# A change to a kernel

A Trainium2 kernel in raw Bass. Each change is traced through the code before it is run; then its result is given, and at the end why.

## The inputs

From the reference program:

~~~python
kernel_name = 'mk_prb_d1_jaxref_r4_4d53b1'
_drawn_inputs = setup_inputs
def setup_inputs(seed: int=0):
    np.random.seed(seed)
    _w = jnp.asarray
    def _L0_attn_setup():
        import jax, jax.numpy as jnp
        import numpy as np
        DECAY_CONSTANT = 1.0
        def _build_decay_matrices(weight, decay_value, S, dtype):
            i = jnp.arange(S)[:, None]
            j = jnp.arange(S)[None, :]
            mask = j >= i
            e = jnp.where(mask, (j - i).astype(dtype), jnp.asarray(0.0, dtype))
            dv0 = jnp.clip(decay_value[0, 0], 0.9, 1.0).astype(dtype)
            dv1 = jnp.clip(decay_value[1, 0], 0.9, 1.0).astype(dtype)
            w0 = weight[0].astype(dtype)
            w1 = weight[1].astype(dtype)
            Wr = jnp.where(mask, w0[:, None] * (dv0 ** e / DECAY_CONSTANT), jnp.asarray(0.0, dtype))
            Wc = jnp.where(mask, w1[None, :] * dv1 ** (e / DECAY_CONSTANT), jnp.asarray(0.0, dtype))
            return (Wr, Wc)
        key = jax.random.key(seed)
        kx, kw = jax.random.split(key)
        B, E, S = (4, 512, 512)
        x = jax.random.normal(kx, (B, E, S), dtype=jnp.float32)
        weight = jax.random.normal(kw, (2, S), dtype=jnp.float32)
        bias = jnp.zeros((S,), dtype=jnp.float32)
        decay_value = jnp.ones((2, 1), dtype=jnp.float32)
        return {'x': x, 'weight': weight, 'bias': bias, 'decay_value': decay_value}
    _L0_attn_in = _L0_attn_setup()
    def _L0_ffn_setup():
        import jax, jax.numpy as jnp
        import numpy as np
        E = 8
        TOP_K = 2
        D = 512
        M = 1792
        B, S = (2, 512)
        key = jax.random.key(seed)
        kx, kg, k1, k2, k3 = jax.random.split(key, 5)
        x = jax.random.normal(kx, (B, S, D), dtype=jnp.float32)
        gate_w = jax.random.normal(kg, (D, E), dtype=jnp.float32) / np.sqrt(D)
        w1 = jax.random.normal(k1, (E, D, M), dtype=jnp.float32) / np.sqrt(D)
        w2 = jax.random.normal(k2, (E, M, D), dtype=jnp.float32) / np.sqrt(M)
        w3 = jax.random.normal(k3, (E, D, M), dtype=jnp.float32) / np.sqrt(D)
        return {'x': x, 'gate_w': gate_w, 'w1': w1, 'w2': w2, 'w3': w3}
    _L0_ffn_in = _L0_ffn_setup()
    _d = {'L0_attn_x': _L0_attn_in['x'], 'L0_attn_weight': _L0_attn_in['weight'], 'L0_attn_bias': _L0_attn_in['bias'], 'L0_attn_decay_value': _L0_attn_in['decay_value'], 'L0_ffn_gate_w': _L0_ffn_in['gate_w'], 'L0_ffn_w1': _L0_ffn_in['w1'], 'L0_ffn_w2': _L0_ffn_in['w2'], 'L0_ffn_w3': _L0_ffn_in['w3']}
    _x0 = _d['L0_attn_x']
    _d['L0_attn_x'] = jax.random.normal(jax.random.fold_in(jax.random.key(seed), 1), (2, 1024, 512), dtype=_x0.dtype)
    del _x0
    return _d
def setup_inputs(seed=0):
    import zlib
    import numpy as np
    out = dict(_drawn_inputs(seed))
    spreads = {'L0_attn_bias': (0.0, 0.289), 'L0_attn_decay_value': (1.0, 0.2)}
    factors = {}
    for name, (base, spread) in spreads.items():
        noise = np.random.default_rng([zlib.crc32(name.encode()), seed]).standard_normal(out[name].shape)
        drawn = base * np.exp(spread * noise) if base else spread * noise
        out[name] = jnp.asarray(drawn.astype(out[name].dtype))
    for name, factor in factors.items():
        out[name] = (out[name] * factor).astype(out[name].dtype)
    return out
~~~

## The kernel

This version passes the check below. Parts that the changes do not touch are left out, as marked.

~~~python
from contextlib import ExitStack
import concourse.bass as bass
from concourse import mybir
F32 = mybir.dt.float32
F32R = mybir.dt.float32r
I32 = mybir.dt.int32
U32 = mybir.dt.uint32
ALU = mybir.AluOpType
ACT = mybir.ActivationFunctionType
AX_X = mybir.AxisListType.X
ds = bass.ds
# ... lines 12 to 20 stand in the diff
    return [next(d for d in range(1, n + 1) if bufs[(c - d) % n] == bufs[c]) for c in range(n)]
def decay_moe_kernel(nc, x, weight, bias, decay_value, gate_w, w1, w2, w3, out):
    B, S, D = x.shape
    T = B * S
    E, _, M = w1.shape
    NT = T // P
    DC = D // P
    MC = M // len(RAW_BUF)
    NCH = M // MC
    MP = MC // P
    SLOTS = TPS * P
    NS = (TOP_K * T + E * (SLOTS - 1)) // SLOTS
    NST = NS + 1
    NTAB = NST * TPS
# ... lines 35 to 55 stand in the diff
    out_tiles = out[0:T, :].rearrange("(g q p) d -> g p q d", p=P, q=G)
    xn_dram = nc.dram_tensor("xn_rows", (T + P, D), F32).ap()
    xn_tiles = xn_dram[0:T, :].rearrange("(t p) d -> t p d", p=P)
    ctx = ExitStack()
    with ctx:
        ctx.enter_context(nc.allow_non_contiguous_dma(reason="small vectors"))
        at = [nc.sbuf_base + (-nc.sbuf_base) % 64]
        def place(name, shape, dt, offset=None):
            size = 4
            for n in shape[1:]:
                size *= n
            if offset is None:
                offset = at[0]
# ... lines 69 to 76 stand in the diff
            w2_at.append(at[0])
            w2_hi.append(place(f"w2_hi{b}", [P, W2E], F32R))
            w2_lo.append(place(f"w2_lo{b}", [P, W2E], F32R))
        o = w2_at[1]
        power = [place(f"power{k}", [P, D], F32, o + 4 * D * k) for k in range(2)]
        w1_row = place("w1_row", [P, D], F32, o + 8 * D)
# ... lines 83 to 89 stand in the diff
        silu, g, gT_hi, gT_lo, y = [], [], [], [], []
        for j in range(2):
            silu.append(place(f"silu{j}", [P, MC], F32, o)); o += 4 * MC
        for j in range(TPS):
            g.append(place(f"g{j}", [P, MC], F32, o)); o += 4 * MC
        for j in range(TPS):
            gT_hi.append(place(f"gT_hi{j}", [P, MP, P], F32R, o)); o += 4 * MC
            gT_lo.append(place(f"gT_lo{j}", [P, MP, P], F32R, o)); o += 4 * MC
        for j in range(TPS):
            y.append(place(f"y{j}", [P, D], F32, o)); o += 4 * D
        assert o <= x_at + 4 * NT * D
        xg = [place(f"x_rows{j}", [P, D], F32) for j in range(TPS)]
        xT_at = at[0]
# ... lines 103 to 115 stand in the diff
        rev = place("rev", [P, E], F32)
        sb_iota = place("sb_iota", [P, NST], F32)
        spare = place("spare", [P, 1], F32)
        dv = place("dv", [P, 2], F32)
        w0_col = place("w0_col", [P, DC], F32)
        gate = place("gate", [P, DC, E], F32)
# ... lines 122 to 142 left out
        id_f = [place(f"id_f{n}", [P, NTAB], F32) for n in range(3)]
        ids = place("ids", [P, NTAB], U32)
        gather_ids = place("gather_ids", [P, TPS], U32)
        scatter_ids = place("scatter_ids", [P, TPS], U32)
        assert at[0] <= nc.sbuf_usable_end, (at[0], nc.sbuf_usable_end)
# ... lines 148 to 155 stand in the diff
        table_ps = out_ps[3][:, 0:2 * NTAB]
        def sem(name):
            return ctx.enter_context(nc.semaphore(name))
        x_loaded = [sem(f"x_loaded{n}") for n in range(NG)]
        small_loaded = sem("small_loaded")
        consts_ready = sem("consts_ready")
# ... lines 162 to 166 left out
        xn_stored = [sem(f"xn_stored{q}") for q in range(G)]
# ... lines 168 to 171 left out
        decay_added = sem("decay_added")
# ... lines 173 to 178 left out
        prefix_full = sem("prefix_full")
        tab_ready = sem("tab_ready")
# ... lines 181 to 184 left out
        hi13_done = sem("hi13_done")
        hi2_done = sem("hi2_done")
        lo13_done = sem("lo13_done")
        lo2_done = sem("lo2_done")
        chunk_used = sem("chunk_used")
        ids_copied = sem("ids_copied")
        gathered = [sem(f"gathered{j}") for j in range(TPS)]
        xT_full = sem("xT_full")
        xT_hi_done = sem("xT_hi_done")
        xT_ready = sem("xT_ready")
        ab_full = sem("ab_full")
        silu_ready = sem("silu_ready")
        g_ready = sem("g_ready")
        gT_full = sem("gT_full")
        gT_hi_done = sem("gT_hi_done")
        gT_ready = sem("gT_ready")
        out_full = sem("out_full")
        y_ready = sem("y_ready")
        y_added = sem("y_added")
        NT_ROW, EXPERT_ROW = 0, 1
        def tiles_of(eng, s):
            return eng.value_load(tab[0:1, NT_ROW, ds(s, 1)], min_val=0, max_val=TPS)
        def expert_of(eng, s):
            return eng.value_load(tab[0:1, EXPERT_ROW, ds(s, 1)], min_val=0, max_val=E - 1)
        def for_tiles(eng, nt, body, between=None):
            for j in reversed(range(TPS)):
                if j:
                    with eng.If(nt > j):
                        body(j)
                else:
                    body(j)
                if between:
                    between(TPS - 1 - j)
        def bc(ap, shape):
            return ap.to_broadcast(shape)
        block = ctx.enter_context(nc.Block())
        @block.sync
        def _(sp):
            for n in range(NG):
                sp.dma_start(xs[:, n * G:(n + 1) * G, :], x_tiles[n]).then_inc(x_loaded[n], 16)
            with sp.Fori(0, NG) as i:
                for q in range(G):
                    sp.wait_ge(xn_ready, i * G + q + 1)
                    sp.dma_start(xn_tiles[ds(i * G + q, 1)].rearrange("a p d -> (a p) d"),
                                 xn[q][:, :]).then_inc(xn_stored[q], 16)
            with sp.Fori(0, NG) as i:
                sp.wait_ge(base_ready, (i + 1) * G)
                sp.dma_start(out_tiles[ds(i, 1)].rearrange("a p q d -> (a p) q d"),
                             xs[:, ds(i * G, G), :]).then_inc(base_stored, 16)
            sp.wait_ge(tab_ready, 1)
            def load_chunk(expert, c, buf):
                w13_dst = raw[buf][:, 0:W13].rearrange("p (k h m) -> p k h m", k=DC, h=2)
                for h, w in enumerate((w1, w3)):
                    src = w[ds(expert, 1), :, c * MC:(c + 1) * MC].rearrange("a (k p) m -> (a p) k m", p=P)
                    sp.dma_start(w13_dst[:, :, h, :], src).then_inc(raw_loaded[buf], 16)
# ... lines 240 to 250 stand in the diff
                        if n == NCH:
                            expert = expert_of(sp, s + 1)
                        load_chunk(expert, c, RAW_BUF[c])
# ... lines 254 to 259 stand in the diff
            pool.iota(token1[:, :], pattern=[[P, NT]], base=1, channel_multiplier=1,
                      allow_small_or_imprecise_dtypes=True).then_inc(consts_ready, 1)
            pool.iota(rev[:, :], pattern=[[-1, E]], base=E, channel_multiplier=0,
                      allow_small_or_imprecise_dtypes=True).then_inc(consts_ready, 1)
            pool.iota(sb_iota[:, :], pattern=[[1, NST]], base=0, channel_multiplier=0,
# ... lines 265 to 278 stand in the diff
            with pool.Fori(0, NG) as i:
                for q in range(G):
                    pool.wait_ge(decay_added, i * G + (q + 1 + DECAY_CREDIT))
                    xt = xs[:, ds(i * G + q, 1), :].rearrange("p a d -> p (a d)")
                    pool.tensor_tensor(xt, xt, bias_row[:, :], ALU.add).then_inc(base_ready, 1)
            def lo2(c, s, n):
                pool.wait_ge(hi2_done, s * NCH + (n + 1))
                pool.tensor_tensor(w2_lo[W2_BUF[c]][:, :], raw[RAW_BUF[c]][:, W13:W13 + W2E],
                                   w2_hi[W2_BUF[c]][:, :].bitcast(F32), ALU.subtract).then_inc(lo2_done, 1)
            def gather(s):
                pool.tensor_copy(gather_ids[:, :], ids[:, ds(s * TPS, TPS)]).then_inc(ids_copied, 1)
                pool.reg_add(copies, copies, 1)
                for j in reversed(range(TPS)):
                    pool.wait_ge(spare_stored, 32)
                    pool.wait_ge(ids_copied, copies)
                    pool.indirect_dma_start(xg[j][:, :], None, xn_dram,
                                            bass.IndirectOffsetOnAxis(ap=gather_ids[:, j:j + 1], axis=0))\
                        .then_inc(gathered[j], 16)
            added = pool.alloc_register("added")
            computed = pool.alloc_register("computed")
            copies = pool.alloc_register("copies")
            for r, start in ((added, 0), (computed, Y_CREDIT), (copies, 0)):
                pool.reg_mov(r, start)
            pool.wait_ge(ids_ready, 1)
            for q in range(G):
# ... lines 304 to 308 left out
            with pool.Fori(0, NS) as s:
                nt = tiles_of(pool, s)
                with pool.If(nt > 0):
                    for n in range(1, NCH + 1):
                        lo2(n % NCH, s, n)
                        if n == 2:
                            pool.wait_ge(xT_full, s * TPS + TPS)
                            gather(s + 1)
                        if n == 1:
                            with pool.If(s > 0):
                                pool.wait_ge(y_added, added)
                            pool.tensor_copy(scatter_ids[:, :], ids[:, ds(s * TPS, TPS)]).then_inc(ids_copied, 1)
                            pool.reg_add(copies, copies, 1)
                            pool.wait_ge(ids_copied, copies)
                    def add(j):
                        pool.reg_add(computed, computed, 1)
                        pool.reg_add(added, added, 16)
                        pool.wait_ge(spare_stored, 32)
                        pool.wait_ge(y_ready, computed)
                        pool.indirect_dma_start(out, bass.IndirectOffsetOnAxis(ap=scatter_ids[:, j:j + 1], axis=0),
                                                y[j][:, :], None, compute_op=ALU.add).then_inc(y_added, 16)
                    for_tiles(pool, nt, add)
            pool.wait_ge(y_added, added)
        @block.scalar
        def _(act):
            act.dma_start(dv[:, :], decay_value.rearrange("k a -> a k").to_broadcast([P, 2])).then_inc(small_loaded, 16)
            act.dma_start(w1_row[:, :], weight[1:2, :].to_broadcast([P, D])).then_inc(small_loaded, 16)
            act.dma_start(bias_row[:, :], bias.rearrange("(a d) -> a d", a=1).to_broadcast([P, D]))\
# ... lines 337 to 340 left out
            act.activation(sd[:, :], ve[:, :], ACT.Sqrt).then_inc(sd_ready, 1)
            with act.Fori(0, NG) as i:
                for q in range(G):
                    act.wait_ge(xnT_full, i * G + q + 1)
                    act.activation(xnT[q][:, :, :].rearrange("p k t -> p (k t)"), ab[q % 2][:, :], ACT.Copy)\
# ... lines 346 to 378 stand in the diff
            for r in (units, turned, tiles):
                act.reg_mov(r, 0)
            with act.Fori(0, NS) as s:
                nt = tiles_of(act, s)
                with act.If(nt > 0):
                    for step in range(NCH + 1):
                        def unit(j):
                            if step > 0:
# ... lines 387 to 406 stand in the diff
                        act.wait_ge(ids_copied, s * 2 + 2)
                        act.activation(y[j][:, :], out_ps[j][:, :], ACT.Copy,
                                       scale=slot_w[:, ds(s * TPS + j, 1)]).then_inc(y_ready, 1)
                    for_tiles(act, nt, result)
        @block.vector
        def _(dve):
            steps = [0]
            def chain(ins):
                steps[0] += 1
                ins.then_inc(dve_step, 1)
                dve.wait_ge(dve_step, steps[0])
# ... lines 418 to 431 stand in the diff
                n = D - k * P
                last = dve.tensor_tensor(decay[:, k, 0:n], power[1][:, 0:n], w1_row[:, k * P:D], ALU.mult)
            chain(last)
            for k in range(DC):
                n = D - k * P
                dve.scalar_tensor_tensor(decay[:, k, 0:n], power[0][:, 0:n], w0_col[:, k:k + 1],
                                         decay[:, k, 0:n], ALU.mult, ALU.add).then_inc(decay_ready, 1)
            for n in range(NG):
                dve.wait_ge(x_loaded[n], 16)
                for t in range(n * G, (n + 1) * G):
                    last = dve.bn_stats(stats[:, t, :], xs[:, t, :])
            chain(last)
            for t in range(NT):
                last = dve.bn_aggr(mv[:, t, :], stats[:, t, :])
            chain(last)
            dve.tensor_scalar(ve[:, :], mv[:, :, 1], EPS, None, ALU.add).then_inc(ve_ready, 1)
# ... lines 448 to 452 left out
            chain(dve.tensor_scalar(nt1[:, :], nt1[:, :], -0.5, 1.5, ALU.mult, ALU.add))
            chain(dve.tensor_tensor(rstd[:, :], rs[:, :], nt1[:, :], ALU.mult))
            def normalize(i, q):
                dve.wait_ge(xn_stored[q], i * 16 + XN_CREDIT)
                t = i * G + q
                dve.tensor_scalar(xn[q][:, :], xs[:, ds(t, 1), :].rearrange("p a d -> p (a d)"),
                                  mv[:, ds(t, 1), 0], rstd[:, ds(t, 1)],
                                  ALU.subtract, ALU.mult).then_inc(xn_ready, 1)
            dve.tensor_scalar(xn[0][:, :], xs[:, 0, :], mv[:, 0, 0:1], rstd[:, 0:1],
                              ALU.subtract, ALU.mult).then_inc(xn_ready, 1)
            with dve.Fori(0, NG) as i:
                for q in range(G):
                    if q < G - 1:
                        normalize(i, q + 1)
                    else:
                        with dve.If(i < NG - 1):
# ... lines 469 to 475 stand in the diff
            def by_e(v):
                return bc(v[:, :].unsqueeze(1), te)
            dve.wait_ge(logits_full, NT)
            lg = logits.rearrange("p (t e) -> p t e", e=E)
            chain(dve.tensor_reduce(V[0][:, :], lg, AX_X, ALU.max))
            dve.tensor_tensor(R[0][:, :, :], lg, over_e(V[0]), ALU.subtract).then_inc(shifted_ready, 1)
            dve.wait_ge(exp_ready, 1)
            chain(dve.tensor_reduce(V[1][:, :], R[1][:, :, :], AX_X, ALU.add))
            chain(dve.reciprocal(V[2][:, :], V[1][:, :]))
            chain(dve.tensor_tensor(R[2][:, :, :], R[1][:, :, :], over_e(V[2]), ALU.mult))
            for k, (p, hot) in enumerate(((2, 4), (5, 6))):
                chain(dve.tensor_reduce(V[3 + k][:, :], R[p][:, :, :], AX_X, ALU.max))
                chain(dve.tensor_tensor(R[3][:, :, :], R[p][:, :, :], over_e(V[3 + k]), ALU.is_equal))
                chain(dve.tensor_tensor(R[3][:, :, :], R[3][:, :, :], by_e(rev), ALU.mult))
                chain(dve.tensor_reduce(V[5][:, :], R[3][:, :, :], AX_X, ALU.max))
                chain(dve.tensor_tensor(R[hot][:, :, :], by_e(rev), over_e(V[5]), ALU.is_equal))
                if k == 0:
                    chain(dve.scalar_tensor_tensor(R[5][:, :, :], R[4][:, :, :], -2.0, R[2][:, :, :],
                                                   ALU.mult, ALU.add))
            dve.tensor_tensor(R[7][:, :, :], R[4][:, :, :], R[6][:, :, :], ALU.add).then_inc(chosen_ready, 1)
            chain(dve.tensor_tensor(V[5][:, :], V[3][:, :], V[4][:, :], ALU.add))
# ... lines 497 to 499 left out
            dve.wait_ge(prefix_full, 1)
            chain(dve.tensor_copy(R[0][:, :, :], total_ps.rearrange("p (t e) -> p t e", e=E)))
            a, b, k = 0, 1, 1
            while k < NT:
                dve.tensor_copy(R[b][:, 0:k, :], R[a][:, 0:k, :])
                chain(dve.tensor_tensor(R[b][:, k:NT, :], R[a][:, k:NT, :], R[a][:, 0:NT - k, :], ALU.add))
# ... lines 506 to 538 left out
            chain(dve.tensor_scalar(Q[2][:, :, :], Q[1][:, :, :], 0.0, None, ALU.is_gt))
            for k in range(1, TPS):
                chain(dve.scalar_tensor_tensor(Q[2][:, :, :], Q[1][:, :, :], float(k * P), Q[2][:, :, :],
                                               ALU.is_gt, ALU.add))
            chain(dve.scalar_tensor_tensor(Q[1][:, :, :], Q[0][:, :, :], 0.0, Q[2][:, :, :],
                                           ALU.is_ge, ALU.mult))
            chain(dve.tensor_reduce(tab_f[:, NT_ROW, :], Q[1][:, :, :], AX_X, ALU.add))
            dve.tensor_copy(tab[:, :, :], tab_f[:, :, :]).then_inc(tab_ready, 1)
            chain(dve.tensor_tensor(rank[:, :, :], rank[:, :, :], by_e(first_slot), ALU.add))
            for k, hot in enumerate((4, 6)):
                chain(dve.tensor_tensor(R[3 + 2 * k][:, :, :], R[hot][:, :, :], rank[:, :, :], ALU.mult))
                chain(dve.tensor_reduce(slot_f[:, k, :], R[3 + 2 * k][:, :, :], AX_X, ALU.add))
# ... lines 551 to 557 left out
            for q in range(G):
                dve.wait_ge(xn_stored[q], 16 * NG + XN_CREDIT)
            for k in range(TOP_K):
                for t in range(NT):
                    kt = k * NT + t
                    dve.tensor_scalar(pick_lane[:, kt, :], lane_iota[:, :], lane_f[:, k, t:t + 1], None,
                                      ALU.is_equal)
                    dve.tensor_scalar(pick_tile[:, kt, 0, :], lane_iota[:, 0:NTAB], tile_f[:, k, t:t + 1],
                                      token1[:, t:t + 1], ALU.is_equal, ALU.mult)
                    dve.tensor_scalar(pick_tile[:, kt, 1, :], lane_iota[:, 0:NTAB], tile_f[:, k, t:t + 1],
                                      top_w[:, k, t:t + 1], ALU.is_equal, ALU.mult).then_inc(pick_ready, 1)
            def lo13(c, s, n, h):
                part = slice(h * W13 // 2, (h + 1) * W13 // 2)
                dve.wait_ge(hi13_done, s * (2 * NCH) + (2 * n + h + 1))
                ins = dve.tensor_tensor(w13_lo[W13_BUF[c]][:, part], raw[RAW_BUF[c]][:, part],
# ... lines 573 to 580 stand in the diff
            dve.tensor_scalar(id_f[0][:, :], id1, 0.0, spare[:, 0:1], ALU.is_equal, ALU.mult)
# ... lines 582 to 595 stand in the diff
            dve.reg_mov(turned, 0)
            with dve.Fori(0, NS) as s:
                nt = tiles_of(dve, s)
                with dve.If(nt > 0):
                    for step in range(NCH + 1):
                        def unit(j):
                            if step > 0:
# ... lines 603 to 609 stand in the diff
                                dve.reg_add(units, units, 1)
                                dve.wait_ge(silu_ready, units)
# ... lines 612 to 632 stand in the diff
            pe.wait_ge(decay_ready, DC)
            with pe.Fori(0, NG) as i:
                for q in range(G):
                    if q < G - 1:
                        turn_xn(i, q + 1)
                    else:
                        with pe.If(i < NG - 1):
                            turn_xn(i + 1, 0)
                    pe.wait_ge(xnT_ready, i * G + q + 1)
                    for k in range(DC):
                        last = pe.matmul(logits[:, ds((i * G + q) * E, E)], xnT[q][:, k, :], gate[:, k, :],
                                         start=(k == 0), stop=(k == DC - 1))
# ... lines 645 to 735 stand in the diff
    import numpy as _np
    import concourse.bacc as _bacc
    from concourse import mybir as _mybir
    from concourse.bass_utils import run_bass_kernel_spmd as _run
    nc = _bacc.Bacc("TRN2", target_bir_lowering=False, num_devices=1)
    arrays, args = {}, []
    for name in _INS:
        a = _np.ascontiguousarray(inputs[name])
        arrays[f"in_{name}_dram"] = a
        args.append(nc.dram_tensor(f"in_{name}_dram", a.shape, _mybir.dt.from_np(a.dtype), kind="ExternalInput").ap())
    B, S, D = inputs['L0_attn_x'].shape
    out = nc.dram_tensor("out_0_dram", (B * S + 128, D), _mybir.dt.from_np(_np.dtype('float32')),
# ... lines 748 to 750 left out
    return r.results[0]["out_0_dram"][:B * S].reshape(B, S, D)
~~~

## The check

Each version is built for the chip and then run in the instruction-level simulator with its race detector on. The run must end, and the outputs must be finite and agree with the reference within bounds. A version can fail by a data race, a semaphore race, a deadlock, NaN or inf, wrong values, a read of memory that it has not written, or a refusal by the build. The simulator fills memory that was never written with NaN and refuses most reads of bytes that still belong to an earlier tile. The race detector takes semaphore waits and drains, with what follows from them, as order. Queue order serves between TensorE's matmuls and transposes, except in the row-tile case below; on another engine it does not order a compute instruction's write after an earlier compute instruction's read, whatever the distance. It also counts as data races, when nothing orders them, two engines on one PSUM bank and 32-partition quadrant, reads included; two matmuls from different row tiles of one tiling mode into one bank and quadrant; and two Pool instructions in which different Q7 cores both read or both write the same 16 partitions, the cores being counted from each operand's start partition. A wait on an engine's compute instruction covers its earlier compute instructions. Most reads of SBUF or PSUM bytes last written under another tensor's name are refused, padding included.

## Change 1, to the kernel above

~~~diff
--- before.py
+++ after.py
@@ -12,9 +12,9 @@
 P = 128
 TOP_K = 2
 EPS = 1e-5
-TPS = 4
+TPS = 5
 RAW_BUF = [0, 1, 2, 0, 1, 2, 1]
-W13_BUF = [0, 1, 2, 1, 2, 1, 2]
+W13_BUF = [0, 1, 2, 0, 1, 2, 3]
 W2_BUF = [0, 1, 2, 0, 1, 2, 3]
 def reuse_distance(bufs):
     n = len(bufs)
@@ -35,21 +35,19 @@
     G = 4
     NG = NT // G
     NKT = TOP_K * NT
-    MAX_SB = T // SLOTS
+    MAX_SB = -(-T // SLOTS)
     W13 = DC * 2 * MC
     W2E = MP * D
-    RAW_DIST, W13_DIST, W2_DIST = map(reuse_distance, (RAW_BUF, W13_BUF, W2_BUF))
+    RAW_DIST, W2_DIST = map(reuse_distance, (RAW_BUF, W2_BUF))
     def w2_used(k):
         q, r = divmod(k, NCH)
         return q * (NCH - 1) + r + 1 if r < NCH - 1 else (q + 1) * (NCH - 1) + 1
-    def w13_used(k):
-        return w2_used(k) if k % NCH == 0 else w2_used(k - 1)
-    RAW_CREDIT = 1 + max(RAW_DIST[n % NCH] - n - 1 for n in range(1, NCH + 1))
-    USED_CREDIT = 1 + max(-min(w13_used(n - W13_DIST[n % NCH]), w2_used(n - W2_DIST[n % NCH]))
-                          for n in range(1, NCH + 1))
+    RAW_CREDIT = 1 + max(RAW_DIST[n % NCH] - n - 1 for n in range(2, NCH + 2))
+    USED_CREDIT = 1 + max(-w2_used(n - W2_DIST[n % NCH]) for n in range(1, NCH + 1))
     DECAY_CREDIT = 2
     XN_CREDIT = 16
     G_CREDIT = 2
+    GT_CREDIT = 1
     Y_CREDIT = 1
     xf = x.rearrange("b s d -> (b s) d")
     x_tiles = xf.rearrange("(g q p) d -> g p q d", p=P, q=G)
@@ -69,8 +67,11 @@
                 at[0] += size + (-size) % 64
             return nc.alloc_sbuf_tensor_at(name, shape, dt, offset=offset)
         raw = [place(f"w_raw{b}", [P, W13 + W2E], F32) for b in range(3)]
-        w13_hi = [place(f"w13_hi{b}", [P, W13], F32R) for b in range(3)]
-        w13_lo = [place(f"w13_lo{b}", [P, W13], F32R) for b in range(3)]
+        w13_at, w13_hi, w13_lo = [], [], []
+        for b in range(4):
+            w13_at.append(at[0])
+            w13_hi.append(place(f"w13_hi{b}", [P, W13], F32R))
+            w13_lo.append(place(f"w13_lo{b}", [P, W13], F32R))
         w2_at = []
         w2_hi, w2_lo = [], []
         for b in range(4):
@@ -83,7 +84,9 @@
         bias_row = place("bias_row", [P, D], F32, o + 12 * D)
         decay = place("decay", [P, DC, D], F32, o + 16 * D)
         zeros = place("zeros", [P, D], F32, o + (16 + 4 * DC) * D)
-        assert (20 + 4 * DC) * D <= at[0] - o
+        diagonal = place("diagonal", [P, D], F32, o + (20 + 4 * DC) * D)
+        ones_row = place("ones_row", [P, D], F32, o + (24 + 4 * DC) * D)
+        assert (28 + 4 * DC) * D <= at[0] - o
         x_at = at[0]
         xs = place("xs", [P, NT, D], F32)
         o = x_at
@@ -103,13 +106,13 @@
         xT_hi = [place(f"xT_hi{j}", [P, DC, P], F32R) for j in range(TPS)]
         xT_lo = [place(f"xT_lo{j}", [P, DC, P], F32R) for j in range(TPS)]
         pick_tile = place("pick_tile", [P, NKT, 2, NTAB], F32, xT_at)
-        xn_at = at[0]
-        xn = [place(f"xn{q}", [P, D], F32) for q in range(G)]
-        xnT = [place(f"xnT{q}", [P, DC, P], F32) for q in range(G)]
+        xn_at = w13_at[3]
+        xn = [place(f"xn{q}", [P, D], F32, xn_at + 4 * D * q) for q in range(G)]
+        xnT = [place(f"xnT{q}", [P, DC, P], F32, xn_at + 4 * D * (G + q)) for q in range(G)]
         pick_lane = place("pick_lane", [P, NKT, P], F32, xn_at)
-        ident = place("ident", [P, D], F32)
+        ident = place("ident", [P, P], F32)
         before = place("before", [P, P], F32)
-        ones = place("ones", [P, D], F32)
+        ones = place("ones", [P, P], F32)
         lane_iota = place("lane_iota", [P, P], F32)
         scrap = place("scrap", [P, 16], F32)
         token1 = place("token1", [P, NT], F32)
@@ -148,8 +151,9 @@
         def psum(name):
             return ctx.enter_context(nc.psum_tensor(name, [P, D], F32))
         ab = [psum(f"ab{b}") for b in range(2)]
-        gT_ps = [psum(f"gT_ps{b}") for b in range(2)]
+        gT_ps = psum("gT_ps")
         out_ps = [psum(f"out_ps{j}") for j in range(TPS)]
+        decay_ps = [gT_ps, out_ps[TPS - 1]]
         logits = out_ps[0][:, 0:NT * E]
         prefix_ps = out_ps[1][:, 0:NT * E]
         total_ps = out_ps[2][:, 0:NT * E]
@@ -240,11 +244,13 @@
                 src = w2[ds(expert, 1), c * MC:(c + 1) * MC, :].rearrange("a (k p) d -> (a p) k d", p=P)
                 sp.dma_start(raw[buf][:, W13:W13 + W2E].rearrange("p (k d) -> p k d", k=MP), src)\
                     .then_inc(raw_loaded[buf], 16)
-            load_chunk(expert_of(sp, 0), 0, RAW_BUF[0])
+            expert = expert_of(sp, 0)
+            for n in range(2):
+                load_chunk(expert, n, RAW_BUF[n])
             with sp.Fori(0, NS) as s:
                 with sp.If(tiles_of(sp, s) > 0):
                     expert = expert_of(sp, s)
-                    for n in range(1, NCH + 1):
+                    for n in range(2, NCH + 2):
                         c = n % NCH
                         sp.wait_ge(lo13_done, s * NCH + (n + 1 - RAW_DIST[c] + RAW_CREDIT))
                         sp.wait_ge(lo2_done, s * NCH + (n + 1 - RAW_DIST[c] + RAW_CREDIT))
@@ -254,6 +260,7 @@
         @block.gpsimd
         def _(pool):
             pool.memset(zeros[:, :], 0.0).then_inc(consts_ready, 1)
+            pool.memset(ones_row[:, :], 1.0).then_inc(consts_ready, 1)
             pool.memset(ones[:, :], 1.0).then_inc(consts_ready, 1)
             pool.iota(lane_iota[:, :], pattern=[[1, P]], base=0, channel_multiplier=0,
                       allow_small_or_imprecise_dtypes=True).then_inc(consts_ready, 1)
@@ -265,14 +272,16 @@
                       allow_small_or_imprecise_dtypes=True).then_inc(consts_ready, 1)
             pool.iota(spare[:, :], pattern=[[0, 1]], base=T, channel_multiplier=1,
                       allow_small_or_imprecise_dtypes=True).then_inc(consts_ready, 1)
-            pool.wait_ge(consts_ready, 7)
+            pool.wait_ge(consts_ready, 8)
+            pool.affine_select(out=diagonal[:, :], in_=ones_row[:, :], compare_op=ALU.is_equal, fill=0.0, base=0,
+                               pattern=[[-1, D]], channel_multiplier=1).then_inc(consts_ready, 1)
             pool.affine_select(out=ident[:, :], in_=ones[:, :], compare_op=ALU.is_equal, fill=0.0, base=0,
-                               pattern=[[-1, D]], channel_multiplier=1).then_inc(consts_ready, 1)
-            pool.affine_select(out=before[:, :], in_=ones[:, 0:P], compare_op=ALU.is_gt, fill=0.0, base=0,
+                               pattern=[[-1, P]], channel_multiplier=1).then_inc(consts_ready, 1)
+            pool.affine_select(out=before[:, :], in_=ones[:, :], compare_op=ALU.is_gt, fill=0.0, base=0,
                                pattern=[[1, P]], channel_multiplier=-1).then_inc(consts_ready, 1)
             pool.memset(scrap[:, 0:1], 0.0).then_inc(chunk_used, USED_CREDIT)
             pool.memset(scrap[:, 1:2], 0.0).then_inc(lo2_done, RAW_CREDIT)
-            pool.memset(scrap[:, 2:3], 0.0).then_inc(y_ready, Y_CREDIT)
+            pool.memset(scrap[:, 2:4], 0.0).then_inc(y_ready, Y_CREDIT)
             pool.dma_start(xn_dram[T:T + P, :], zeros[:, :]).then_inc(spare_stored, 16)
             pool.dma_start(out[T:T + P, :], zeros[:, :]).then_inc(spare_stored, 16)
             pool.wait_ge(small_loaded, 5 * 16)
@@ -346,33 +355,34 @@
                         .then_inc(xnT_ready, 1)
             act.wait_ge(shifted_ready, 1)
             act.activation(R[1][:, :, :], R[0][:, :, :], ACT.Exp).then_inc(exp_ready, 1)
-            def hi13(s, n):
+            def hi13(s, n, h):
                 c = n % NCH
                 b = RAW_BUF[c]
                 loads = sum(RAW_BUF[m % NCH] == b for m in range(n + 1))
                 act.wait_ge(raw_loaded[b], s * (48 * RAW_BUF.count(b)) + 48 * loads)
-                if n:
-                    act.wait_ge(chunk_used, s * (NCH - 1) + (w13_used(n - W13_DIST[c]) + USED_CREDIT))
-                for h in range(2):
-                    part = slice(h * W13 // 2, (h + 1) * W13 // 2)
-                    act.activation(w13_hi[W13_BUF[c]][:, part], raw[b][:, part], ACT.Copy).then_inc(hi13_done, 1)
+                part = slice(h * W13 // 2, (h + 1) * W13 // 2)
+                act.activation(w13_hi[W13_BUF[c]][:, part], raw[b][:, part], ACT.Copy).then_inc(hi13_done, 1)
             def hi2(s, n):
                 c = n % NCH
                 if n:
                     act.wait_ge(chunk_used, s * (NCH - 1) + (w2_used(n - W2_DIST[c]) + USED_CREDIT))
                 act.activation(w2_hi[W2_BUF[c]][:, :], raw[RAW_BUF[c]][:, W13:W13 + W2E], ACT.Copy)\
                     .then_inc(hi2_done, 1)
-            def turn_hi(s):
-                for n in range(TPS):
-                    j = TPS - 1 - n
-                    act.wait_ge(xT_full, s * TPS + (n + 1))
-                    act.activation(xT_hi[j][:, :, :].rearrange("p k t -> p (k t)"), ab[j % 2][:, :], ACT.Copy)\
-                        .then_inc(xT_hi_done, 1)
+            def turn_hi(s, n):
+                j = TPS - 1 - n
+                act.wait_ge(xT_full, s * TPS + (n + 1))
+                act.activation(xT_hi[j][:, :, :].rearrange("p k t -> p (k t)"), ab[j % 2][:, :], ACT.Copy)\
+                    .then_inc(xT_hi_done, 1)
             act.wait_ge(tab_ready, 1)
-            hi13(0, 0)
-            hi2(0, 0)
+            act.activation(scrap[:, 4:5], scrap[:, 3:4], ACT.Silu)
+            for n in range(2):
+                for h in range(2):
+                    hi13(0, n, h)
+                if n == 0:
+                    hi2(0, 0)
             act.wait_ge(base_stored, 16 * NG)
-            turn_hi(0)
+            for n in range(TPS):
+                turn_hi(0, n)
             units = act.alloc_register("act_units")
             turned = act.alloc_register("act_turned")
             tiles = act.alloc_register("act_tiles")
@@ -387,20 +397,20 @@
                                 act.reg_add(turned, turned, 1)
                                 act.wait_ge(gT_full, turned)
                                 act.activation(gT_hi[j][:, :, :].rearrange("p k t -> p (k t)"),
-                                               gT_ps[j % 2][:, 0:MC], ACT.Copy).then_inc(gT_hi_done, 1)
+                                               gT_ps[:, 0:MC], ACT.Copy).then_inc(gT_hi_done, 1)
                             if step < NCH:
                                 act.reg_add(units, units, 1)
                                 act.wait_ge(ab_full, units)
                                 act.activation(silu[j % 2][:, :], ab[j % 2][:, 0:MC], ACT.Silu)\
                                     .then_inc(silu_ready, 1)
                         def split(place):
-                            n = step + 1
-                            if place == 1 and n <= NCH:
-                                hi13(s, n)
-                            if place == 2 and n <= NCH:
-                                hi2(s, n)
+                            if step == NCH:
+                                turn_hi(s + 1, place)
+                            elif place in (1, 2):
+                                hi13(s, step + 2, place - 1)
+                            elif place == 3:
+                                hi2(s, step + 1)
                         for_tiles(act, nt, unit, split)
-                    turn_hi(s + 1)
                     def result(j):
                         act.reg_add(tiles, tiles, 1)
                         act.wait_ge(out_full, tiles)
@@ -418,14 +428,14 @@
             dve.memset(scrap[:, 8:9], 0.0).then_inc(decay_added, DECAY_CREDIT)
             dve.memset(scrap[:, 9:10], 0.0).then_inc(lo13_done, RAW_CREDIT)
             dve.memset(scrap[:, 10:11], 0.0).then_inc(g_ready, G_CREDIT)
-            dve.memset(scrap[:, 11:12], 0.0).then_inc(gT_ready, G_CREDIT)
+            dve.memset(scrap[:, 11:12], 0.0).then_inc(gT_ready, GT_CREDIT)
             for q in range(G):
                 dve.memset(scrap[:, 12 + q:13 + q], 0.0).then_inc(xn_stored[q], XN_CREDIT)
             dve.wait_ge(small_loaded, 5 * 16)
             chain(dve.tensor_scalar(dv[:, :], dv[:, :], 0.9, 1.0, ALU.max, ALU.min))
-            dve.wait_ge(consts_ready, 9)
+            dve.wait_ge(consts_ready, 11)
             for k in range(2):
-                last = dve.tensor_tensor_scan(power[k][:, :], bc(dv[:, k:k + 1], [P, D]), ident[:, :], 0.0,
+                last = dve.tensor_tensor_scan(power[k][:, :], bc(dv[:, k:k + 1], [P, D]), diagonal[:, :], 0.0,
                                               ALU.mult, ALU.add)
             chain(last)
             for k in range(DC):
@@ -469,7 +479,7 @@
                             normalize(nc.s_assert_within(i + 1, 1, NG - 1), 0)
                     dve.wait_ge(decay_full, i * G + q + 1)
                     xt = xs[:, ds(i * G + q, 1), :].rearrange("p a d -> p (a d)")
-                    dve.tensor_tensor(xt, gT_ps[q % 2][:, :], xt, ALU.add).then_inc(decay_added, 1)
+                    dve.tensor_tensor(xt, decay_ps[q % 2][:, :], xt, ALU.add).then_inc(decay_added, 1)
             te = [P, NT, E]
             def over_e(v):
                 return bc(v[:, :].unsqueeze(2), te)
@@ -573,8 +583,9 @@
                                         w13_hi[W13_BUF[c]][:, part].bitcast(F32), ALU.subtract)
                 if h == 1:
                     ins.then_inc(lo13_done, 1)
-            for h in range(2):
-                lo13(0, 0, 0, h)
+            for n in range(2):
+                for h in range(2):
+                    lo13(n, 0, n, h)
             dve.wait_ge(table_full, 1)
             id1 = table_ps[:, 0:NTAB]
             dve.tensor_copy(slot_w[:, :], table_ps[:, NTAB:2 * NTAB])
@@ -582,14 +593,14 @@
             chain(dve.tensor_scalar(id_f[1][:, :], id1, -1.0, 0.0, ALU.add, ALU.max))
             chain(dve.tensor_tensor(id_f[2][:, :], id_f[0][:, :], id_f[1][:, :], ALU.add))
             dve.tensor_copy(ids[:, :], id_f[2][:, :]).then_inc(ids_ready, 1)
-            def turn_lo(s):
-                for n in range(TPS):
-                    j = TPS - 1 - n
-                    dve.wait_ge(xT_hi_done, s * TPS + (n + 1))
-                    dve.tensor_tensor(xT_lo[j][:, :, :].rearrange("p k t -> p (k t)"), ab[j % 2][:, :],
-                                      xT_hi[j][:, :, :].rearrange("p k t -> p (k t)").bitcast(F32),
-                                      ALU.subtract).then_inc(xT_ready, 1)
-            turn_lo(0)
+            def turn_lo(s, n):
+                j = TPS - 1 - n
+                dve.wait_ge(xT_hi_done, s * TPS + (n + 1))
+                dve.tensor_tensor(xT_lo[j][:, :, :].rearrange("p k t -> p (k t)"), ab[j % 2][:, :],
+                                  xT_hi[j][:, :, :].rearrange("p k t -> p (k t)").bitcast(F32),
+                                  ALU.subtract).then_inc(xT_ready, 1)
+            for n in range(TPS):
+                turn_lo(0, n)
             units = dve.alloc_register("dve_units")
             turned = dve.alloc_register("dve_turned")
             dve.reg_mov(units, 0)
@@ -603,7 +614,7 @@
                                 dve.reg_add(turned, turned, 1)
                                 dve.wait_ge(gT_hi_done, turned)
                                 dve.tensor_tensor(gT_lo[j][:, :, :].rearrange("p k t -> p (k t)"),
-                                                  gT_ps[j % 2][:, 0:MC],
+                                                  gT_ps[:, 0:MC],
                                                   gT_hi[j][:, :, :].rearrange("p k t -> p (k t)").bitcast(F32),
                                                   ALU.subtract).then_inc(gT_ready, 1)
                             if step < NCH:
@@ -612,21 +623,22 @@
                                 dve.tensor_tensor(g[j][:, :], ab[j % 2][:, MC:2 * MC], silu[j % 2][:, :],
                                                   ALU.mult).then_inc(g_ready, 1)
                         def split(place):
-                            n = step + 1
-                            if place in (1, 2) and n <= NCH:
+                            n = step + 2
+                            if step == NCH:
+                                turn_lo(s + 1, place)
+                            elif place in (1, 2):
                                 lo13(n % NCH, s, n, place - 1)
                         for_tiles(dve, nt, unit, split)
-                    turn_lo(s + 1)
         @block.tensor
         def _(pe):
             def turn(dst, src, *done):
                 for k in range(DC):
-                    last = pe.transpose(dst[:, k * P:(k + 1) * P], src[:, k * P:(k + 1) * P], ident[:, 0:P])
+                    last = pe.transpose(dst[:, k * P:(k + 1) * P], src[:, k * P:(k + 1) * P], ident[:, :])
                 last.then_inc(*done)
             def turn_xn(i, q):
                 pe.wait_ge(xn_ready, i * G + q + 1)
                 turn(ab[q % 2], xn[q], xnT_full, 1)
-            pe.wait_ge(consts_ready, 9)
+            pe.wait_ge(consts_ready, 11)
             pe.wait_ge(small_loaded, 5 * 16)
             pe.wait_ge(xn_ready, 1)
             turn(ab[0], xn[0], xnT_full, 1)
@@ -645,91 +657,99 @@
                     last.then_inc(logits_full, 1)
                     pe.wait_ge(decay_added, i * G + (q - 1 + DECAY_CREDIT))
                     for k in range(DC):
-                        last = pe.matmul(gT_ps[q % 2][:, k * P:D], xnT[q][:, k, :], decay[:, k, 0:D - k * P],
+                        last = pe.matmul(decay_ps[q % 2][:, k * P:D], xnT[q][:, k, :], decay[:, k, 0:D - k * P],
                                          start=(k == 0), stop=(k == DC - 1), skip_group_check=True)
                     last.then_inc(decay_full, 1)
             pe.wait_ge(chosen_ready, 1)
             chosen = R[7][:, :, :].rearrange("p t e -> p (t e)")
             pe.matmul(prefix_ps, before[:, :], chosen, start=True, stop=True)
-            pe.matmul(total_ps, ones[:, 0:P], chosen, start=True, stop=True).then_inc(prefix_full, 1)
+            pe.matmul(total_ps, ones[:, :], chosen, start=True, stop=True).then_inc(prefix_full, 1)
             for kt in range(NKT):
                 pe.wait_ge(pick_ready, kt + 1)
                 last = pe.matmul(table_ps, pick_lane[:, kt, :],
                                  pick_tile[:, kt, :, :].rearrange("p a n -> p (a n)"),
                                  start=(kt == 0), stop=(kt == NKT - 1))
             last.then_inc(table_full, 1)
-            def turn_rows(s):
-                for n in range(TPS):
-                    j = TPS - 1 - n
-                    pe.wait_ge(gathered[j], s * 16 + 16)
-                    if n >= 2:
-                        pe.wait_ge(xT_ready, s * TPS + (n - 1))
-                    turn(ab[j % 2], xg[j], xT_full, 1)
-            turn_rows(0)
+            def turn_rows(s, n):
+                j = TPS - 1 - n
+                pe.wait_ge(gathered[j], s * 16 + 16)
+                if n >= 2:
+                    pe.wait_ge(xT_ready, s * TPS + (n - 1))
+                turn(ab[j % 2], xg[j], xT_full, 1)
+            for n in range(TPS):
+                turn_rows(0, n)
             before_last = pe.alloc_register("before_last")
             all_g = pe.alloc_register("all_g")
-            before_last_gT = pe.alloc_register("before_last_gT")
+            all_gT = pe.alloc_register("all_gT")
             this_gT = pe.alloc_register("this_gT")
             tiles = pe.alloc_register("tiles")
-            for r, start in ((before_last, G_CREDIT - 1), (all_g, G_CREDIT), (before_last_gT, G_CREDIT - 1),
-                             (this_gT, G_CREDIT + 1), (tiles, Y_CREDIT)):
+            for r, start in ((before_last, G_CREDIT - 1), (all_g, G_CREDIT), (all_gT, GT_CREDIT),
+                             (this_gT, GT_CREDIT + 1), (tiles, Y_CREDIT)):
                 pe.reg_mov(r, start)
+            def turn_g(j):
+                pe.wait_ge(gT_ready, all_gT)
+                for k in range(MP):
+                    last = pe.transpose(gT_ps[:, k * P:(k + 1) * P], g[j][:, k * P:(k + 1) * P], ident[:, :])
+                last.then_inc(gT_full, 1)
+                pe.reg_add(all_gT, all_gT, 1)
+            def up(c, j):
+                w_hi, w_lo = w13_hi[W13_BUF[c]], w13_lo[W13_BUF[c]]
+                pe.wait_ge(g_ready, before_last)
+                n = 0
+                for k in range(DC):
+                    part = slice(k * 2 * MC, (k + 1) * 2 * MC)
+                    for lhs, rhs in ((xT_hi, w_hi), (xT_hi, w_lo), (xT_lo, w_hi)):
+                        last = pe.matmul(ab[j % 2][:, :], lhs[j][:, k, :], rhs[:, part],
+                                         start=(n == 0), stop=(n == 3 * DC - 1))
+                        n += 1
+                last.then_inc(ab_full, 1)
+                pe.reg_add(before_last, before_last, 1)
+                pe.reg_add(all_g, all_g, 1)
+            def down(c, j):
+                v_hi, v_lo = w2_hi[W2_BUF[c]], w2_lo[W2_BUF[c]]
+                pe.wait_ge(gT_ready, this_gT)
+                pe.reg_add(this_gT, this_gT, 1)
+                n = 0
+                for k in range(MP):
+                    part = slice(k * D, (k + 1) * D)
+                    for lhs, rhs in ((gT_hi, v_hi), (gT_hi, v_lo), (gT_lo, v_hi)):
+                        last = pe.matmul(out_ps[j][:, :], lhs[j][:, k, :], rhs[:, part],
+                                         start=(c == 0 and n == 0),
+                                         stop=(c == NCH - 1 and n == 3 * MP - 1))
+                        n += 1
+                if c == NCH - 1:
+                    last.then_inc(out_full, 1)
+                    pe.reg_add(tiles, tiles, 1)
+                elif j == 0:
+                    last.then_inc(chunk_used, 1)
             with pe.Fori(0, NS) as s:
                 nt = tiles_of(pe, s)
                 with pe.If(nt > 0):
-                    for step in range(NCH + 1):
+                    for step in range(NCH):
                         pe.wait_ge(g_ready, all_g)
-                        if step < NCH:
-                            pe.wait_ge(lo13_done, s * NCH + (step + 1 + RAW_CREDIT))
-                            if step == 0:
-                                pe.wait_ge(xT_ready, s * TPS + TPS)
-                            w_hi, w_lo = w13_hi[W13_BUF[step]], w13_lo[W13_BUF[step]]
+                        pe.wait_ge(lo13_done, s * NCH + (step + 1 + RAW_CREDIT))
+                        if step == 0:
+                            pe.wait_ge(xT_ready, s * TPS + TPS)
                         def unit(j):
                             if step > 0:
-                                pe.wait_ge(gT_ready, before_last_gT)
-                                for k in range(MP):
-                                    last = pe.transpose(gT_ps[j % 2][:, k * P:(k + 1) * P],
-                                                        g[j][:, k * P:(k + 1) * P], ident[:, 0:P])
-                                last.then_inc(gT_full, 1)
-                                pe.reg_add(before_last_gT, before_last_gT, 1)
-                            if step < NCH:
-                                pe.wait_ge(g_ready, before_last)
-                                n = 0
-                                for k in range(DC):
-                                    part = slice(k * 2 * MC, (k + 1) * 2 * MC)
-                                    for lhs, rhs in ((xT_hi, w_hi), (xT_hi, w_lo), (xT_lo, w_hi)):
-                                        last = pe.matmul(ab[j % 2][:, :], lhs[j][:, k, :], rhs[:, part],
-                                                         start=(n == 0), stop=(n == 3 * DC - 1))
-                                        n += 1
-                                last.then_inc(ab_full, 1)
-                                pe.reg_add(before_last, before_last, 1)
-                                pe.reg_add(all_g, all_g, 1)
+                                turn_g(j)
+                            up(step, j)
                         for_tiles(pe, nt, unit)
-                        if step == NCH:
-                            turn_rows(s + 1)
                         if step > 0:
-                            c = step - 1
-                            pe.wait_ge(lo2_done, s * NCH + (c + 1 + RAW_CREDIT))
-                            if c == 0:
+                            pe.wait_ge(lo2_done, s * NCH + (step + RAW_CREDIT))
+                            if step == 1:
                                 pe.wait_ge(y_ready, tiles)
-                            v_hi, v_lo = w2_hi[W2_BUF[c]], w2_lo[W2_BUF[c]]
-                            def down(j):
-                                pe.wait_ge(gT_ready, this_gT)
-                                pe.reg_add(this_gT, this_gT, 1)
-                                n = 0
-                                for k in range(MP):
-                                    part = slice(k * D, (k + 1) * D)
-                                    for lhs, rhs in ((gT_hi, v_hi), (gT_hi, v_lo), (gT_lo, v_hi)):
-                                        last = pe.matmul(out_ps[j][:, :], lhs[j][:, k, :], rhs[:, part],
-                                                         start=(c == 0 and n == 0),
-                                                         stop=(c == NCH - 1 and n == 3 * MP - 1))
-                                        n += 1
-                                if c == NCH - 1:
-                                    last.then_inc(out_full, 1)
-                                    pe.reg_add(tiles, tiles, 1)
-                                elif j == 0:
-                                    last.then_inc(chunk_used, 1)
-                            for_tiles(pe, nt, down)
+                            for_tiles(pe, nt, lambda j: down(step - 1, j))
+                    pe.wait_ge(g_ready, all_g)
+                    pe.wait_ge(lo2_done, s * NCH + (NCH + RAW_CREDIT))
+                    def finish(place):
+                        turn_rows(s + 1, place)
+                        if place:
+                            tile = TPS - place
+                            with pe.If(nt > tile):
+                                down(NCH - 1, tile)
+                    for_tiles(pe, nt, turn_g, finish)
+                    down(NCH - 1, 0)
 _INS = ['L0_attn_x', 'L0_attn_weight', 'L0_attn_bias', 'L0_attn_decay_value', 'L0_ffn_gate_w',
         'L0_ffn_w1', 'L0_ffn_w2', 'L0_ffn_w3']
 def kernel(**inputs):
~~~

### Trace

1. The diff, in order.
- TPS goes from 4 to 5, W13_BUF uses four buffers, and MAX_SB becomes a ceiling.
- W13_DIST and `w13_used` go, RAW_CREDIT covers n = 2..8, and GT_CREDIT = 1.
- A fourth `w13_hi`/`w13_lo` pair; `diagonal` and `ones_row` lie over w2 space; `xn`, `xnT` and `pick_lane` lie over w13[3]; `ident` and `ones` shrink to [P, P].
- PSUM: one `gT_ps`, five `out_ps`, and `decay_ps`.
- SP preloads two chunks. Pool gains a memset and an affine_select, and its `y_ready` memset covers `scrap[:, 2:4]`.
- ACT: hi13 by halves, two steps ahead; `turn_hi` per place; a new Silu from `scrap[:, 3:4]` to `scrap[:, 4:5]`.
- DVE: waits of 11, `diagonal` in the scan, and lo13 and turn_lo moved.
- PE: `turn_g`, `up`, `down` and `finish`.

2. Shapes. T = 2048, NT = 16, SLOTS = 640, NS = (4096 + 8*639)//640 = 14, NST = 15, NTAB = 75, MAX_SB = 4. `lane_iota[:, 0:75]` fits in 128 columns, and `out_ps[3][:, 0:150]` fits in 512. PSUM holds 2 + 1 + 5 = 8 banks, exactly the eight that the Trainium skill's PSUM page gives.

3. Overlays.
- w13[3] holds 2*8192 = 16384 bytes; xn plus xnT need 16384, and so does pick_lane (32*128*4).
- pick_tile needs 32*2*75*4 = 19200, against 20480 for xT.
- w2[1..3] is 24576 bytes, and the last overlay ends at 22528.
- The xs overlay sums to 2048 + 5120 + 10240 + 10240 = 27648, under 32768.

SBUF growth is about 3 KiB from the visible parts; the rest of the sum is in lines left out.

4. Are overlay bytes rewritten too early? w13[3] is first written by hi13(0, 6) at step 4, after ACT has waited on `ab_full`, which follows the table matmuls in PE order. zeros, diagonal and ones_row lie in w2[3], written by hi2(0, 6) at step 5. By then the scan is long done, and `spare_stored` precedes the gathers, which precede `xT_full`. bias_row is covered by `act.wait_ge(base_stored, 16 * NG)`. These close.

5. Constants. Before the wait Pool increments for zeros, ones_row, ones, lane_iota, token1, rev, sb_iota and spare: 8. Three selects make 11, which DVE and PE await. The select patterns [[-1, D]] and [[-1, P]] match their operands.

6. w13 without `chunk_used`. At step 1 ACT writes chunk 3 into buffer 0, last read by chunk 0 at step 0. With nt = 1, does ACT know that chunk 0 is finished? `unit(0)` of step 0 waited for the last `ab_full`, so yes. Step 4 writes buffer 3; step 5 writes chunk 7 into buffer 0 after chunk 3; step 6 writes chunk 8 into buffer 1 after chunk 4. Each previous reader finished at an earlier step.

7. Raw loads. RAW_DIST = [4, 2, 4, 3, 3, 3, 2] and RAW_CREDIT = 1 + max(1, ...) = 2. For n = 2 the wait is 7s + 1, meaning 7s - 1 real chunks, which covers chunk 7s - 2, the previous owner. For n = 8 it waits for chunk 6's lo13 and lo2; hi2(6) runs at step 5 and hi13(8) at step 6, so nothing waits on itself. The hi13 load count for n = 8 on buffer 1 is 4, or 144s + 192, as loaded. USED_CREDIT = 2: hi2(6) waits 6s + 3, meaning chunk 0 of this s, which is issued after the previous chunk 6's reads.

8. Single gT_ps. `all_gT` starts at 1 and the credit is 1; every later transpose needs one more DVE subtract, which itself waits for `gT_hi_done`. `this_gT` starts at 2, the first real subtract. ACT, DVE and PE thus take the bank in turn.

9. Odd tile count. j = 0 of one step and j = 4 of the next both use ab[0] and silu[0]. `pe.wait_ge(g_ready, all_g)` at the start of each step makes every g complete first. Inside a step, `before_last` leaves at most one outstanding.

10. Tail. PE runs turn_g(4), rows 0, turn_g(3), rows 1, down(6, 4), turn_g(2), rows 2 and so on. ACT and DVE run unit(4), turn 0, unit(3), turn 1. Rows 2 needs `xT_ready` from turn_lo place 0, which both engines reach before unit(2). Tiles 4, 3, 2, 1, 0 are consumed in the order in which they were turned. No cycle appears. `decay_ps` alternates two banks under the unchanged `decay_added` wait.

11. The new ACT instruction is `act.activation(scrap[:, 4:5], scrap[:, 3:4], ACT.Silu)`. The writer of its input is `pool.memset(scrap[:, 2:4], 0.0).then_inc(y_ready, Y_CREDIT)`. What orders the two? ACT's nearest wait is `tab_ready` from DVE. DVE's printed waits before that, besides those on its own `dve_step`, are `small_loaded`, `consts_ready` 11, `x_loaded`, `xn_stored`, `decay_full`, `logits_full`, `exp_ready` and `prefix_full`.

12. Does any of those follow the memset? `consts_ready` reaches 11 with the `before` select, and Pool issues the `chunk_used`, `lo2_done` and `y_ready` memsets after that. That wait covers earlier instructions, not these later ones. `xn_stored` comes from SP before its base loop. PE's waits come from `xn_ready`, `xnT_ready`, `decay_added` and `chosen_ready`, on DVE and ACT, besides the consts. Pool's later signals are `y_ready`, `spare_stored` and `base_ready`. `base_ready` is awaited by SP in its base loop, and ACT learns of it only through `raw_loaded` in hi13 or through `base_stored`; both waits stand after the Silu. `y_ready` is awaited by PE at step 1.

13. Could DVE's decay add wait for Pool? It adds into xs after `decay_full` only, and Pool follows it, so the dependency runs from DVE to Pool. Parts of DVE's routing block are left out; no printed line there supplies the order. Architecturally the engines are independent and synchronise only through semaphores, as the Trainium skill's big-picture page states. In time the memset lands long before the Silu, so the value read is zero rather than NaN, but the pair of accesses remains unordered.

14. Weighing. Buffer rotation, credits and tail close on visible lines. The unordered pair is Pool's write of `scrap[:, 3:4]` against ACT's read of it, present on every schedule whatever the timing. The forecast is a data race reported at the Silu preload; the remaining doubt is an unseen DVE wait on a later Pool signal.

Verdict before the run: it fails with a data race (chance of passing: 20 in 100).

### Result

The version failed with a data race.

~~~text
RaceCondition: Single-core race (core 0)
READ(scrap_128) without proper synchronization with prior op WRITE(scrap_128) which is Pool instruction #19, but this READ is only synchronized with Pool instructions through #16.
Prior Instruction I-462 :  PL Memset out=[dt.float32@scrap_128_set+2:[[16, 128], [1, 2]]] mode=Const constant=0  update:S[y_ready]++1
Current Instruction I-753 : ACT Activation wait:S[tab_ready]>=1 out=[dt.float32@scrap_128_set+4:[[16, 128], [1, 1]]] in=[dt.float32@scrap_128_set+3:[[16, 128], [1, 1]], 0, 1, 0] func=ActivationFunctionType.Silu 
~~~

## Trying a fix

Steps 11 to 14 found this fault. I-462 is Pool's memset of `scrap[:, 2:4]`, instruction #19; I-753 is the Silu, covered only through Pool #16. The ACT instruction needs a wait on `y_ready`, which that memset itself raises.

~~~diff
--- before.py
+++ after.py
@@ -375,4 +375,5 @@
                     .then_inc(xT_hi_done, 1)
             act.wait_ge(tab_ready, 1)
+            act.wait_ge(y_ready, Y_CREDIT)
             act.activation(scrap[:, 4:5], scrap[:, 3:4], ACT.Silu)
             for n in range(2):
~~~

Before ACT's own increments, only the memset raises `y_ready`, so a count of `Y_CREDIT` proves that column 3 is written. ACT's later increments follow the new wait in its program, so they cannot race with it. Pool issues the memset after waiting only for its own constants, so no cycle arises, and no space or PSUM is added. The remaining risk is a fault in the rotation, the tail or left-out lines that the early stop hid. Chance of passing: 86 in 100.

The patched version passed the check.

The run confirms that the added wait orders Pool's memset before the Silu, and that no other fault remained for the check to find; the patched version was not run on a chip. The patch cures the fault with one wait on the writer's own semaphore and keeps the preload and the rest of the change. It gives up only an early start of the Silu before the memset. No other printed place shows the same slip.

## Why change 1 failed

The rule that decides the case is the check's own: a wait on an engine's compute instruction covers its earlier compute instructions, not later ones. The original kernel had no such Silu, and no printed ACT instruction of it reads that column.

On a chip the pair is unordered too, since the Trainium skill's big-picture page says engines synchronise only through semaphores. But no printed line reads `scrap[:, 4:5]`, so output harm is unlikely (not run).

The trace in hindsight. The forecast was right. Steps 11 and 12 decided it.

Step 12 is incomplete where it says "Pool's later signals are `y_ready`, `spare_stored` and `base_ready`": printed Pool code later also raises `lo2_done`, `ids_copied`, `gathered` and `y_added`, and the `chunk_used` and `lo2_done` memsets stand there too. None of these orders the memset before the Silu. Its list of PE's waits also omits `small_loaded` and `decay_ready`; by the message neither supplied the order.

Step 4 is wrong on one detail: `ones_row` begins 20480 bytes past `w2_at[1]`, which is the start of `w2_lo[3]`, so Pool's `lo2` for chunk 6 overwrites it, not `hi2(0, 6)`. That `lo2` waits for `hi2_done`, so the step's conclusion stands.

Step 13 admitted left-out DVE routing lines; the message settles that doubt. Its "the memset lands long before the Silu" is a guess about timing. The space figure in step 3 also rested on left-out lines; the patched version, which passed, shows that it fits.

To carry over. When a change adds a read of memory that another engine writes, find the exact instruction that writes it. Then check that some wait before the read, directly or through a chain of waits, covers that instruction, not merely an earlier one on the writer's engine.
